# A change to a kernel

A Trainium2 kernel in Tile. Each change is traced through the code before it is run; then its result is given, and at the end why.

## The reference

~~~python
import numpy as np
import jax
import jax.numpy as jnp
def _softmax(x, axis=-1):
    return jax.nn.softmax(x, axis=axis)
def _gelu(x):
    return jax.nn.gelu(x, approximate=True)
def _silu(x):
    return jax.nn.silu(x)
def _sigmoid(x):
    return jax.nn.sigmoid(x)
def _layernorm(x, axis=-1, eps=1e-05):
    m = jnp.mean(x, axis=axis, keepdims=True)
    v = jnp.var(x, axis=axis, keepdims=True)
    return (x - m) / jnp.sqrt(v + eps)
def _scatter_add(tgt, idx, src, axis=0):
    return tgt.at[idx].add(src)
def _segment_sum(src, seg, n):
    return jax.ops.segment_sum(src, seg, n)
kernel_name = 'mk_seq_postln_d1_jaxref_r4_4009cc'
def setup_inputs(seed: int=0):
    np.random.seed(seed)
    _w = jnp.asarray
    def _L0_attn_setup():
        import jax, jax.numpy as jnp
        import numpy as np
        D_MODEL = 256
        NHEAD = 16
        HEAD_DIM = D_MODEL // NHEAD
        B, L = (4, 1024)
        LN_EPS = 1e-05
        def _retention(v, lam):
            def step(state, v_t):
                state = lam[None, :, None] * state + v_t
                return (state, state)
            v_l_first = jnp.swapaxes(v, 0, 1)
            init = jnp.zeros(v_l_first.shape[1:], dtype=v.dtype)
            _, states = jax.lax.scan(step, init, v_l_first)
            return jnp.swapaxes(states, 0, 1)
        key = jax.random.key(seed)
        ks = jax.random.split(key, 8)
        x = jax.random.normal(ks[0], (B, L, D_MODEL), dtype=jnp.float32)
        sin = jnp.zeros((L, HEAD_DIM), dtype=jnp.float32)
        cos = jnp.zeros((L, HEAD_DIM), dtype=jnp.float32)
        decay = jax.random.uniform(ks[1], (NHEAD, 2, 1), dtype=jnp.float32)
        scale = 0.02
        Wq = jax.random.normal(ks[2], (D_MODEL, D_MODEL), dtype=jnp.float32) * scale
        Wv = jax.random.normal(ks[3], (D_MODEL, D_MODEL), dtype=jnp.float32) * scale
        Wo = jax.random.normal(ks[4], (D_MODEL, D_MODEL), dtype=jnp.float32) * scale
        Wg = jax.random.normal(ks[5], (D_MODEL, D_MODEL), dtype=jnp.float32) * scale
        ln_g = jnp.ones((D_MODEL,), dtype=jnp.float32)
        ln_b = jnp.zeros((D_MODEL,), dtype=jnp.float32)
        return {'x': x, 'sin': sin, 'cos': cos, 'decay': decay, 'Wq': Wq, 'Wv': Wv, 'Wo': Wo, 'Wg': Wg, 'ln_g': ln_g, 'ln_b': ln_b}
    _L0_attn_in = _L0_attn_setup()
    def _L0_ffn_setup():
        import jax, jax.numpy as jnp
        import numpy as np
        TOP_K = 2
        N_EXPERTS = 8
        key = jax.random.key(seed)
        k_x, k_g, k_w1, k_w2 = jax.random.split(key, 4)
        B, S, d_in, d_hid, d_out, E = (8, 512, 256, 512, 256, N_EXPERTS)
        s_gate = float(np.sqrt(6.0 / (d_in + E)))
        s_w1 = float(np.sqrt(6.0 / (d_in + d_hid)))
        s_w2 = float(np.sqrt(6.0 / (d_hid + d_out)))
        x = jax.random.normal(k_x, (B, S, d_in), dtype=jnp.float32)
        gate_W = jax.random.uniform(k_g, (d_in, E), jnp.float32, -s_gate, s_gate)
        W1 = jax.random.uniform(k_w1, (E, d_in, d_hid), jnp.float32, -s_w1, s_w1)
        b1 = jnp.zeros((E, d_hid), jnp.float32)
        W2 = jax.random.uniform(k_w2, (E, d_hid, d_out), jnp.float32, -s_w2, s_w2)
        b2 = jnp.zeros((E, d_out), jnp.float32)
        return {'x': x, 'gate_W': gate_W, 'W1': W1, 'b1': b1, 'W2': W2, 'b2': b2}
    _L0_ffn_in = _L0_ffn_setup()
    _d = {'L0_attn_x': _L0_attn_in['x'], 'L0_attn_sin': _L0_attn_in['sin'], 'L0_attn_cos': _L0_attn_in['cos'], 'L0_attn_decay': _L0_attn_in['decay'], 'L0_attn_Wq': _L0_attn_in['Wq'], 'L0_attn_Wv': _L0_attn_in['Wv'], 'L0_attn_Wo': _L0_attn_in['Wo'], 'L0_attn_Wg': _L0_attn_in['Wg'], 'L0_attn_ln_g': _L0_attn_in['ln_g'], 'L0_attn_ln_b': _L0_attn_in['ln_b'], 'L0_ffn_gate_W': _L0_ffn_in['gate_W'], 'L0_ffn_W1': _L0_ffn_in['W1'], 'L0_ffn_b1': _L0_ffn_in['b1'], 'L0_ffn_W2': _L0_ffn_in['W2'], 'L0_ffn_b2': _L0_ffn_in['b2']}
    _x0 = _d['L0_attn_x']
    _d['L0_attn_x'] = jax.random.normal(jax.random.fold_in(jax.random.key(seed), 1), (2, 4096, 256), dtype=_x0.dtype)
    del _x0
    return _d
def reference(L0_attn_x, L0_attn_sin, L0_attn_cos, L0_attn_decay, L0_attn_Wq, L0_attn_Wv, L0_attn_Wo, L0_attn_Wg, L0_attn_ln_g, L0_attn_ln_b, L0_ffn_gate_W, L0_ffn_W1, L0_ffn_b1, L0_ffn_W2, L0_ffn_b2):
    def _L0_attn_ref(x, sin, cos, decay, Wq, Wv, Wo, Wg, ln_g, ln_b):
        import jax, jax.numpy as jnp
        import numpy as np
        D_MODEL = 256
        NHEAD = 16
        HEAD_DIM = D_MODEL // NHEAD
        B, L = (4, 1024)
        LN_EPS = 1e-05
        def _retention(v, lam):
            def step(state, v_t):
                state = lam[None, :, None] * state + v_t
                return (state, state)
            v_l_first = jnp.swapaxes(v, 0, 1)
            init = jnp.zeros(v_l_first.shape[1:], dtype=v.dtype)
            _, states = jax.lax.scan(step, init, v_l_first)
            return jnp.swapaxes(states, 0, 1)
        del sin, cos
        Bx, Lx, D = x.shape
        H = decay.shape[0]
        Dh = D // H
        q = (x @ Wq.T).reshape(Bx, Lx, H, Dh)
        v = (x @ Wv.T).reshape(Bx, Lx, H, Dh)
        lam = decay[:, 1, 0]
        state = _retention(v, lam)
        y = (q * state).reshape(Bx, Lx, D)
        mu = jnp.mean(y, axis=-1, keepdims=True)
        var = jnp.mean(jnp.square(y - mu), axis=-1, keepdims=True)
        y = (y - mu) * jax.lax.rsqrt(var + LN_EPS) * ln_g + ln_b
        gate = jax.nn.silu(x @ Wg.T)
        y = y * gate
        return y @ Wo.T
    def _L0_ffn_ref(x, gate_W, W1, b1, W2, b2):
        import jax, jax.numpy as jnp
        import numpy as np
        TOP_K = 2
        N_EXPERTS = 8
        E = W1.shape[0]
        d_in = x.shape[-1]
        d_out = W2.shape[-1]
        x_flat = x.reshape(-1, d_in)
        logits = x_flat @ gate_W
        gates = jax.nn.softmax(logits, axis=-1)
        tk_g, tk_i = jax.lax.top_k(gates, TOP_K)
        tk_g = tk_g / (jnp.sum(tk_g, axis=-1, keepdims=True) + 1e-08)
        cw = jnp.sum(jax.nn.one_hot(tk_i, E, dtype=x.dtype) * tk_g[..., None], axis=1)
        out = x_flat
        for e in range(E):
            h = jax.nn.relu(x_flat @ W1[e] + b1[e])
            out = out + cw[:, e:e + 1] * (h @ W2[e] + b2[e])
        return out.reshape(x.shape[:-1] + (d_out,))
    x = L0_attn_x
    x = _layernorm(x + _L0_attn_ref(x, L0_attn_sin, L0_attn_cos, L0_attn_decay, L0_attn_Wq, L0_attn_Wv, L0_attn_Wo, L0_attn_Wg, L0_attn_ln_g, L0_attn_ln_b), axis=-1)
    x = _layernorm(x + _L0_ffn_ref(x, L0_ffn_gate_W, L0_ffn_W1, L0_ffn_b1, L0_ffn_W2, L0_ffn_b2), axis=-1)
    return x
_drawn_inputs = setup_inputs
def setup_inputs(seed=0):
    import zlib
    import numpy as np
    out = dict(_drawn_inputs(seed))
    spreads = {'L0_attn_sin': (0.0, 0.1),
     'L0_attn_cos': (0.0, 0.1),
     'L0_attn_ln_g': (1.0, 0.6),
     'L0_attn_ln_b': (0.0, 0.57),
     'L0_ffn_b1': (0.0, 0.268),
     'L0_ffn_b2': (0.0, 0.1)}
    factors = {}
    for name, (base, spread) in spreads.items():
        noise = np.random.default_rng([zlib.crc32(name.encode()), seed]).standard_normal(out[name].shape)
        drawn = base * np.exp(spread * noise) if base else spread * noise
        out[name] = jnp.asarray(drawn.astype(out[name].dtype))
    for name, factor in factors.items():
        out[name] = (out[name] * factor).astype(out[name].dtype)
    return out
~~~

## The kernel

This version passes the check below.

~~~python
from contextlib import ExitStack
import concourse.bass as bass
import concourse.tile as tile
from concourse import mybir
from concourse.bass import ts
from concourse.masks import make_identity
from concourse._compat import with_exitstack
FP = mybir.dt.float32
AF = mybir.ActivationFunctionType
ALU = mybir.AluOpType
AX = mybir.AxisListType
P = 128
TB = 512
NT = TB // P
EPS = 1e-5
@with_exitstack
def kernel_body(
    ctx: ExitStack,
    tc: tile.TileContext,
    x: bass.AP,
    decay: bass.AP,
    wqT: bass.AP,
    wvT: bass.AP,
    wgT: bass.AP,
    woT: bass.AP,
    ln_g: bass.AP,
    ln_b: bass.AP,
    gate_w: bass.AP,
    w1: bass.AP,
    b1: bass.AP,
    w2: bass.AP,
    b2: bass.AP,
    out: bass.AP,
):
    nc = tc.nc
    B, L, D = x.shape
    H = decay.shape[0]
    E, _, F = w1.shape
    NC = D // P
    NF = F // P
    NB = B * L // TB
    BPS = L // TB
    DH = D // H
    xb = x.rearrange("b (n t p) d -> (b n) p t d", t=NT, p=P)
    ob = out.rearrange("b (n t p) d -> (b n) p t d", t=NT, p=P)
    const = ctx.enter_context(tc.tile_pool(name="const", bufs=1))
    work = ctx.enter_context(tc.tile_pool(name="work", bufs=2))
    small = ctx.enter_context(tc.tile_pool(name="small", bufs=2))
    ps_a = ctx.enter_context(tc.tile_pool(name="ps_a", bufs=3, space=bass.MemoryType.PSUM))
    ps_h = ctx.enter_context(tc.tile_pool(name="ps_h", bufs=3, space=bass.MemoryType.PSUM))
    ps_o = ctx.enter_context(tc.tile_pool(name="ps_o", bufs=2, space=bass.MemoryType.PSUM))
    x_tiles = {}
    def load_x(i):
        t = work.tile([P, NT, D], FP, tag="x", name=f"x_{i}", bufs=3)
        nc.sync.dma_start(out=t, in_=xb[i])
        x_tiles[i] = t
    load_x(0)
    def load_square(name, w):
        t = const.tile([P, NC, D], FP, tag=name, name=name)
        nc.sync.dma_start(out=t, in_=w.rearrange("(c p) o -> p c o", p=P))
        return t
    lam_row = const.tile([1, H], FP, tag="lam_row", name="lam_row")
    nc.scalar.dma_start(out=lam_row, in_=decay[:, 1, :].rearrange("h x -> x h"))
    wv_sb = load_square("wv_sb", wvT)
    wq_sb = load_square("wq_sb", wqT)
    wg_sb = load_square("wg_sb", wgT)
    wo_sb = load_square("wo_sb", woT)
    lng_sb = const.tile([P, NC], FP, tag="lng", name="lng_sb")
    nc.scalar.dma_start(out=lng_sb, in_=ln_g)
    lnb_sb = const.tile([P, NC], FP, tag="lnb", name="lnb_sb")
    nc.scalar.dma_start(out=lnb_sb, in_=ln_b)
    gw_sb = const.tile([P, NC, E], FP, tag="gw", name="gw_sb")
    nc.scalar.dma_start(out=gw_sb, in_=gate_w.rearrange("(c p) e -> p c e", p=P))
    b1_sb = const.tile([P, E * NF], FP, tag="b1", name="b1_sb")
    nc.scalar.dma_start(out=b1_sb, in_=b1)
    b2_sb = const.tile([E, D], FP, tag="b2", name="b2_sb")
    nc.scalar.dma_start(out=b2_sb, in_=b2)
    w1_sb, w2_sb = [], []
    for e in range(E):
        t = const.tile([P, NC, F], FP, tag=f"w1_{e}", name=f"w1_{e}")
        nc.scalar.dma_start(out=t, in_=w1[e].rearrange("(c p) f -> p c f", p=P))
        w1_sb.append(t)
        t = const.tile([P, NF, D], FP, tag=f"w2_{e}", name=f"w2_{e}")
        nc.scalar.dma_start(out=t, in_=w2[e].rearrange("(c p) d -> p c d", p=P))
        w2_sb.append(t)
    if NB > 1:
        load_x(1)
    ident = const.tile([P, P], FP, tag="ident", name="ident")
    make_identity(nc, ident)
    ones_d = const.tile([P, P], FP, tag="ones_d", name="ones_d")
    nc.vector.memset(ones_d, 1.0 / D)
    eps_sb = const.tile([P, 1], FP, tag="eps", name="eps_sb")
    nc.vector.memset(eps_sb, EPS)
    rank_sb = const.tile([P, NT, E], FP, tag="rank", name="rank_sb")
    for e in range(E):
        nc.vector.memset(rank_sb[:, :, e : e + 1], float(E - e))
    lam_ch = const.tile([1, H, DH], FP, tag="lam_ch", name="lam_ch")
    nc.vector.tensor_copy(lam_ch, lam_row.unsqueeze(2).broadcast_to([1, H, DH]))
    lam_flat = lam_ch.rearrange("x h d -> x (h d)")
    lam_ps = ps_a.tile([P, TB], FP, tag="pa", name="lam_ps")
    for c in range(NC):
        nc.tensor.transpose(lam_ps[:, c : c + 1], lam_flat[:, ts(c, P)], ident[:1, :1])
    lam_col = const.tile([P, NC], FP, tag="lam_col", name="lam_col")
    nc.vector.tensor_copy(lam_col, lam_ps[:, :NC])
    ones_t = const.tile([P, TB], FP, tag="ones_t", name="ones_t")
    nc.vector.memset(ones_t, 1.0)
    lam_sb = const.tile([P, NC, TB], FP, tag="lam", name="lam_sb")
    for c in range(NC):
        nc.vector.tensor_scalar_mul(lam_sb[:, c, :], ones_t, lam_col[:, c : c + 1])
    def rstd_of(var, name):
        n = var.shape[1]
        std = small.tile([P, n, 1], FP, tag="std", name=f"std_{name}")
        nc.scalar.activation(std, var, AF.Sqrt, bias=eps_sb)
        r = small.tile([P, n, 1], FP, tag="rstd", name=f"rstd_{name}")
        nc.vector.reciprocal(r, std)
        return r
    def layernorm_rows(src, dst, name):
        mv = small.tile([P, NT, 2], FP, tag="mv", name=f"mv_{name}")
        for t in range(NT):
            st = small.tile([P, 6], FP, tag="bnst", name=f"bnst_{name}_{t}", bufs=4)
            nc.vector.bn_stats(st, src[:, t, :])
            nc.vector.bn_aggr(mv[:, t, :], st)
        r = rstd_of(mv[:, :, 1:2], name)
        for t in range(NT):
            nc.vector.tensor_scalar(
                dst[:, t, :], src[:, t, :], mv[:, t, 0:1], r[:, t, :], ALU.subtract, ALU.mult
            )
    def columns_of(src, dst, name):
        for c in range(NC):
            pt = ps_a.tile([P, TB], FP, tag="pa", name=f"pt_{name}_{c}")
            for t in range(NT):
                nc.tensor.transpose(pt[:, ts(t, P)], src[:, t, ts(c, P)], ident)
            if c % 2 == 0:
                nc.vector.tensor_copy(dst[:, c, :], pt)
            else:
                nc.scalar.copy(dst[:, c, :], pt)
    def project(w, xT, o, name):
        ps = ps_a.tile([P, TB], FP, tag="pa", name=name)
        for c in range(NC):
            nc.tensor.matmul(
                ps, w[:, c, ts(o, P)], xT[:, c, :], start=(c == 0), stop=(c == NC - 1)
            )
        return ps
    def mean_over_channels(src, name):
        ps = ps_a.tile([P, TB], FP, tag="pa", name=name)
        for c in range(NC):
            nc.tensor.matmul(ps, ones_d, src[:, c, :], start=(c == 0), stop=(c == NC - 1))
        return ps
    states = {}
    routed = {}
    def attention(i):
        x_t = x_tiles.pop(i)
        xT = work.tile([P, NC, TB], FP, tag="xT", name=f"xT_{i}")
        columns_of(x_t, xT, f"x_{i}")
        yield
        state = work.tile([P, NC, TB], FP, tag="state", name=f"state_{i}")
        for o in range(NC):
            v_ps = project(wv_sb, xT, o, f"v_{i}_{o}")
            first = i % BPS == 0
            nc.vector.tensor_tensor_scan(
                state[:, o, :],
                lam_sb[:, o, :],
                v_ps,
                0.0 if first else states[i - 1][:, o, TB - 1 : TB],
                ALU.mult,
                ALU.add,
            )
        states[i] = state
        yield
        y = work.tile([P, NC, TB], FP, tag="y", name=f"y_{i}")
        for o in range(NC):
            q_ps = project(wq_sb, xT, o, f"q_{i}_{o}")
            nc.vector.tensor_tensor(y[:, o, :], q_ps, state[:, o, :], ALU.mult)
        yield
        gate = work.tile([P, NC, TB], FP, tag="gate", name=f"gate_{i}")
        for o in range(NC):
            g_ps = project(wg_sb, xT, o, f"g_{i}_{o}")
            nc.scalar.activation(gate[:, o, :], g_ps, AF.Sigmoid)
            nc.vector.tensor_tensor(gate[:, o, :], g_ps, gate[:, o, :], ALU.mult)
        yield
        mu_ps = mean_over_channels(y, f"mu_{i}")
        sq = work.tile([P, NC, TB], FP, tag="sq", name=f"sq_{i}", bufs=1)
        for c in range(NC):
            nc.vector.tensor_tensor(y[:, c, :], y[:, c, :], mu_ps, ALU.subtract)
            nc.gpsimd.tensor_tensor(sq[:, c, :], y[:, c, :], y[:, c, :], ALU.mult)
        yield
        var_ps = mean_over_channels(sq, f"var_{i}")
        rs = work.tile([P, TB], FP, tag="rs", name=f"rs_{i}", bufs=1)
        nc.scalar.activation(rs, var_ps, AF.Sqrt, bias=eps_sb)
        nc.vector.reciprocal(rs, rs)
        for c in range(NC):
            nc.vector.tensor_tensor(y[:, c, :], y[:, c, :], rs, ALU.mult)
            nc.vector.tensor_scalar(
                y[:, c, :], y[:, c, :], lng_sb[:, c : c + 1], lnb_sb[:, c : c + 1],
                ALU.mult, ALU.add,
            )
            nc.gpsimd.tensor_tensor(y[:, c, :], y[:, c, :], gate[:, c, :], ALU.mult)
        yield
        r = work.tile([P, NT, D], FP, tag="r", name=f"r_{i}", bufs=1)
        for t in range(NT):
            o_ps = ps_a.tile([P, TB], FP, tag="pa", name=f"ao_{i}_{t}")
            for c in range(NC):
                nc.tensor.matmul(
                    o_ps[:, :D], y[:, c, ts(t, P)], wo_sb[:, c, :],
                    start=(c == 0), stop=(c == NC - 1),
                )
            nc.vector.tensor_tensor(r[:, t, :], o_ps[:, :D], x_t[:, t, :], ALU.add)
        yield
        x1 = work.tile([P, NT, D], FP, tag="x1", name=f"x1_{i}")
        layernorm_rows(r, x1, f"a{i}")
        yield
        x1T = work.tile([P, NC, TB], FP, tag="x1T", name=f"x1T_{i}")
        columns_of(x1, x1T, f"x1_{i}")
        yield
        lg_ps = ps_a.tile([P, NT, E], FP, tag="pa", name=f"lg_{i}")
        for t in range(NT):
            for c in range(NC):
                nc.tensor.matmul(
                    lg_ps[:, t, :], x1T[:, c, ts(t, P)], gw_sb[:, c, :],
                    start=(c == 0), stop=(c == NC - 1),
                )
        def stat(name):
            return small.tile([P, NT, 1], FP, tag=name, name=f"{name}_{i}")
        def row(name):
            return small.tile([P, NT, E], FP, tag=name, name=f"{name}_{i}")
        def wide(s):
            return s.broadcast_to([P, NT, E])
        m = stat("m")
        nc.vector.tensor_reduce(m, lg_ps, AX.X, ALU.max)
        g = row("g")
        nc.vector.tensor_tensor(g, lg_ps, wide(m), ALU.subtract)
        nc.scalar.activation(g, g, AF.Exp)
        den = stat("den")
        nc.vector.tensor_reduce(den, g, AX.X, ALU.add)
        nc.vector.reciprocal(den, den)
        nc.vector.tensor_tensor(g, g, wide(den), ALU.mult)
        yield
        def largest(src, name):
            top = stat(f"top{name}")
            nc.vector.tensor_reduce(top, src, AX.X, ALU.max)
            eq = row(f"eq{name}")
            nc.vector.tensor_tensor(eq, src, wide(top), ALU.is_equal)
            nc.vector.tensor_tensor(eq, eq, rank_sb, ALU.mult)
            best = stat(f"best{name}")
            nc.vector.tensor_reduce(best, eq, AX.X, ALU.max)
            hot = row(f"hot{name}")
            nc.vector.tensor_tensor(hot, eq, wide(best), ALU.is_equal)
            return top, hot
        top1, hot1 = largest(g, "1")
        rest = row("rest")
        nc.vector.scalar_tensor_tensor(rest, hot1, -2.0, g, ALU.mult, ALU.add)
        top2, hot2 = largest(rest, "2")
        yield
        tot = stat("tot")
        nc.vector.tensor_tensor(tot, top1, top2, ALU.add)
        nc.vector.tensor_scalar_add(tot, tot, 1e-8)
        nc.vector.reciprocal(tot, tot)
        cw = row("cw")
        nc.vector.tensor_tensor(hot1, hot1, hot2, ALU.add)
        nc.vector.tensor_tensor(cw, g, hot1, ALU.mult)
        nc.vector.tensor_tensor(cw, cw, wide(tot), ALU.mult)
        ct_ps = ps_a.tile([E, TB], FP, tag="pa", name=f"ct_{i}")
        for t in range(NT):
            nc.tensor.transpose(ct_ps[:, ts(t, P)], cw[:, t, :], ident)
        cwT = small.tile([E, TB], FP, tag="cwT", name=f"cwT_{i}")
        nc.scalar.copy(cwT, ct_ps)
        yield
        acc = work.tile([P, NT, D], FP, tag="acc", name=f"acc_{i}")
        for t in range(NT):
            bb_ps = ps_a.tile([P, TB], FP, tag="pa", name=f"bb_{i}_{t}")
            nc.tensor.matmul(bb_ps[:, :D], cwT[:, ts(t, P)], b2_sb, start=True, stop=True)
            nc.vector.scalar_tensor_tensor(
                acc[:, t, :], x1[:, t, :], 2.0, bb_ps[:, :D], ALU.mult, ALU.add
            )
        routed[i] = (x1T, cw, acc)
    def expert_hidden(i, e, x1T):
        hT = work.tile([P, NF, TB], FP, tag="hT", name=f"hT_{i}_{e}")
        for f in range(NF):
            ph = ps_h.tile([P, TB], FP, tag="ph", name=f"ph_{i}_{e}_{f}")
            for c in range(NC):
                nc.tensor.matmul(
                    ph, w1_sb[e][:, c, ts(f, P)], x1T[:, c, :],
                    start=(c == 0), stop=(c == NC - 1),
                )
            k = e * NF + f
            nc.scalar.activation(hT[:, f, :], ph, AF.Relu, bias=b1_sb[:, k : k + 1])
        return hT
    def expert_out(i, e, hT, cw, acc):
        for t in range(NT):
            po = ps_o.tile([P, D], FP, tag="po", name=f"po_{i}_{e}_{t}")
            for f in range(NF):
                nc.tensor.matmul(
                    po, hT[:, f, ts(t, P)], w2_sb[e][:, f, :],
                    start=(f == 0), stop=(f == NF - 1),
                )
            nc.vector.scalar_tensor_tensor(
                acc[:, t, :], po, cw[:, t, e : e + 1], acc[:, t, :], ALU.mult, ALU.add
            )
        if e == E - 1:
            res = work.tile([P, NT, D], FP, tag="res", name=f"res_{i}")
            layernorm_rows(acc, res, f"f{i}")
            nc.sync.dma_start(out=ob[i], in_=res)
    for _ in attention(0):
        pass
    pending = None
    for i in range(NB):
        if i + 2 < NB:
            load_x(i + 2)
        ahead = attention(i + 1) if i + 1 < NB else iter(())
        x1T, cw, acc = routed.pop(i)
        for e in range(E):
            hT = expert_hidden(i, e, x1T)
            next(ahead, None)
            if pending is not None:
                expert_out(*pending)
            pending = (i, e, hT, cw, acc)
            next(ahead, None)
        for _ in ahead:
            pass
    expert_out(*pending)
def kernel(**inputs):
    import numpy as _np
    import concourse.bacc as _bacc
    import concourse.tile as _tile
    from concourse import mybir as _mybir
    from concourse.bass_utils import run_bass_kernel_spmd as _run
    a = {name[3:]: _np.asarray(v) for name, v in inputs.items()}
    def columns(v):
        return v.reshape(-1, P).T
    laid = {
        "x": a["attn_x"],
        "decay": a["attn_decay"],
        "wqT": a["attn_Wq"].T,
        "wvT": a["attn_Wv"].T,
        "wgT": a["attn_Wg"].T,
        "woT": a["attn_Wo"].T,
        "ln_g": columns(a["attn_ln_g"]),
        "ln_b": columns(a["attn_ln_b"]),
        "gate_w": a["ffn_gate_W"],
        "w1": a["ffn_W1"],
        "b1": columns(a["ffn_b1"]),
        "w2": a["ffn_W2"],
        "b2": a["ffn_b2"],
    }
    nc = _bacc.Bacc("TRN2", target_bir_lowering=False, num_devices=1)
    arrays, args = {}, []
    for name, v in laid.items():
        v = _np.ascontiguousarray(v)
        arrays[f"in_{name}_dram"] = v
        args.append(nc.dram_tensor(f"in_{name}_dram", v.shape, _mybir.dt.from_np(v.dtype), kind="ExternalInput").ap())
    args.append(nc.dram_tensor("out_0_dram", laid["x"].shape, _mybir.dt.float32, kind="ExternalOutput").ap())
    with _tile.TileContext(nc) as tc:
        kernel_body(tc, *args)
    r = _run(nc, [arrays], core_ids=[0])
    return r.results[0]["out_0_dram"]
~~~

## The check

Each version is built for the chip and then run in the instruction-level simulator with its race detector on. The run must end, and the outputs must be finite and agree with the reference within bounds. A version can fail by a data race, a semaphore race, a deadlock, NaN or inf, wrong values, a read of memory that it has not written, or a refusal by the build. The simulator fills memory that was never written with NaN and refuses most reads of bytes that still belong to an earlier tile. Tile gives a tile its slot at its first write; tiles of one tag take their slots in the order in which the code first writes them, while other ready work may be reordered; a deadlock over slots is found when the kernel is built.

## Change 1, to the kernel above

~~~diff
--- before.py
+++ after.py
@@ -2,17 +2,21 @@
 import concourse.bass as bass
 import concourse.tile as tile
 from concourse import mybir
-from concourse.bass import ts
+from concourse.bass import ds, ts
 from concourse.masks import make_identity
 from concourse._compat import with_exitstack
 FP = mybir.dt.float32
+I32 = mybir.dt.int32
 AF = mybir.ActivationFunctionType
 ALU = mybir.AluOpType
 AX = mybir.AxisListType
 P = 128
 TB = 512
 NT = TB // P
+SL = 256
+NS = SL // P
 EPS = 1e-5
+GROUPS = (12, 4)
 @with_exitstack
 def kernel_body(
     ctx: ExitStack,
@@ -41,11 +45,14 @@
     NB = B * L // TB
     BPS = L // TB
     DH = D // H
+    assert sum(GROUPS) == NB
     xb = x.rearrange("b (n t p) d -> (b n) p t d", t=NT, p=P)
     ob = out.rearrange("b (n t p) d -> (b n) p t d", t=NT, p=P)
     const = ctx.enter_context(tc.tile_pool(name="const", bufs=1))
     work = ctx.enter_context(tc.tile_pool(name="work", bufs=2))
     small = ctx.enter_context(tc.tile_pool(name="small", bufs=2))
+    slot = ctx.enter_context(tc.tile_pool(name="slot", bufs=2))
+    dram = ctx.enter_context(tc.tile_pool(name="dram", bufs=1, space=bass.MemoryType.DRAM))
     ps_a = ctx.enter_context(tc.tile_pool(name="ps_a", bufs=3, space=bass.MemoryType.PSUM))
     ps_h = ctx.enter_context(tc.tile_pool(name="ps_h", bufs=3, space=bass.MemoryType.PSUM))
     ps_o = ctx.enter_context(tc.tile_pool(name="ps_o", bufs=2, space=bass.MemoryType.PSUM))
@@ -54,46 +61,40 @@
         t = work.tile([P, NT, D], FP, tag="x", name=f"x_{i}", bufs=3)
         nc.sync.dma_start(out=t, in_=xb[i])
         x_tiles[i] = t
-    load_x(0)
     def load_square(name, w):
         t = const.tile([P, NC, D], FP, tag=name, name=name)
-        nc.sync.dma_start(out=t, in_=w.rearrange("(c p) o -> p c o", p=P))
+        nc.scalar.dma_start(out=t, in_=w.rearrange("(c p) o -> p c o", p=P))
         return t
+    load_x(0)
     lam_row = const.tile([1, H], FP, tag="lam_row", name="lam_row")
     nc.scalar.dma_start(out=lam_row, in_=decay[:, 1, :].rearrange("h x -> x h"))
     wv_sb = load_square("wv_sb", wvT)
     wq_sb = load_square("wq_sb", wqT)
     wg_sb = load_square("wg_sb", wgT)
-    wo_sb = load_square("wo_sb", woT)
     lng_sb = const.tile([P, NC], FP, tag="lng", name="lng_sb")
     nc.scalar.dma_start(out=lng_sb, in_=ln_g)
     lnb_sb = const.tile([P, NC], FP, tag="lnb", name="lnb_sb")
     nc.scalar.dma_start(out=lnb_sb, in_=ln_b)
+    load_x(1)
+    wo_sb = load_square("wo_sb", woT)
     gw_sb = const.tile([P, NC, E], FP, tag="gw", name="gw_sb")
     nc.scalar.dma_start(out=gw_sb, in_=gate_w.rearrange("(c p) e -> p c e", p=P))
-    b1_sb = const.tile([P, E * NF], FP, tag="b1", name="b1_sb")
-    nc.scalar.dma_start(out=b1_sb, in_=b1)
-    b2_sb = const.tile([E, D], FP, tag="b2", name="b2_sb")
-    nc.scalar.dma_start(out=b2_sb, in_=b2)
-    w1_sb, w2_sb = [], []
-    for e in range(E):
-        t = const.tile([P, NC, F], FP, tag=f"w1_{e}", name=f"w1_{e}")
-        nc.scalar.dma_start(out=t, in_=w1[e].rearrange("(c p) f -> p c f", p=P))
-        w1_sb.append(t)
-        t = const.tile([P, NF, D], FP, tag=f"w2_{e}", name=f"w2_{e}")
-        nc.scalar.dma_start(out=t, in_=w2[e].rearrange("(c p) d -> p c d", p=P))
-        w2_sb.append(t)
-    if NB > 1:
-        load_x(1)
     ident = const.tile([P, P], FP, tag="ident", name="ident")
     make_identity(nc, ident)
-    ones_d = const.tile([P, P], FP, tag="ones_d", name="ones_d")
-    nc.vector.memset(ones_d, 1.0 / D)
-    eps_sb = const.tile([P, 1], FP, tag="eps", name="eps_sb")
-    nc.vector.memset(eps_sb, EPS)
+    ones = const.tile([P, P], FP, tag="ones", name="ones")
+    nc.vector.memset(ones, 1.0)
+    tri = const.tile([P, P], FP, tag="tri", name="tri")
+    nc.gpsimd.affine_select(
+        out=tri, in_=ones, compare_op=ALU.is_gt, fill=0.0, base=0,
+        pattern=[[1, P]], channel_multiplier=-1,
+    )
+    half_neg = const.tile([P, NT, 1], FP, tag="half_neg", name="half_neg")
+    nc.vector.memset(half_neg, -0.5)
     rank_sb = const.tile([P, NT, E], FP, tag="rank", name="rank_sb")
     for e in range(E):
         nc.vector.memset(rank_sb[:, :, e : e + 1], float(E - e))
+    nc.vector.tensor_scalar_mul(lng_sb, lng_sb, 0.5)
+    nc.vector.tensor_scalar_mul(lnb_sb, lnb_sb, 0.5)
     lam_ch = const.tile([1, H, DH], FP, tag="lam_ch", name="lam_ch")
     nc.vector.tensor_copy(lam_ch, lam_row.unsqueeze(2).broadcast_to([1, H, DH]))
     lam_flat = lam_ch.rearrange("x h d -> x (h d)")
@@ -107,33 +108,55 @@
     lam_sb = const.tile([P, NC, TB], FP, tag="lam", name="lam_sb")
     for c in range(NC):
         nc.vector.tensor_scalar_mul(lam_sb[:, c, :], ones_t, lam_col[:, c : c + 1])
-    def rstd_of(var, name):
+    MAXS = 4 + 14
+    m_tab = const.tile([1, MAXS, E], FP, tag="m_tab", name="m_tab")
+    nc.gpsimd.iota(m_tab, [[1, MAXS], [0, E]], base=0, channel_multiplier=0,
+                   allow_small_or_imprecise_dtypes=True)
+    e_tab = const.tile([1, MAXS, E], FP, tag="e_tab", name="e_tab")
+    nc.gpsimd.iota(e_tab, [[0, MAXS], [1, E]], base=0, channel_multiplier=0,
+                   allow_small_or_imprecise_dtypes=True)
+    class Group:
+        def __init__(self, k, n_blocks):
+            self.k, self.n_blocks = k, n_blocks
+            self.cap = n_blocks * TB
+            self.dump = E * self.cap
+            rows = self.dump + SL
+            self.xs = dram.tile([rows, D], FP, tag=f"xs_{k}", name=f"xs_{k}")
+            self.ys = dram.tile([rows, D], FP, tag=f"ys_{k}", name=f"ys_{k}")
+            self.first = const.tile([P, E], FP, tag=f"first_{k}", name=f"first_{k}")
+            nc.gpsimd.iota(self.first, [[self.cap, E]], base=0, channel_multiplier=0,
+                           allow_small_or_imprecise_dtypes=True)
+            self.base = self.first
+            self.taken = const.tile([1, E], FP, tag=f"taken_{k}", name=f"taken_{k}")
+            nc.vector.memset(self.taken, 0.0)
+            self.off = const.tile([1, MAXS, E], FP, tag=f"off_{k}", name=f"off_{k}")
+            nc.vector.tensor_scalar(
+                self.off, m_tab, float(SL), float(-self.dump), ALU.mult, ALU.add
+            )
+    groups = [Group(k, n) for k, n in enumerate(GROUPS)]
+    place = {}
+    for gr in groups:
+        for j in range(gr.n_blocks):
+            place[len(place)] = (gr, j)
+    def rstd_of(var, name, eps=EPS):
         n = var.shape[1]
-        std = small.tile([P, n, 1], FP, tag="std", name=f"std_{name}")
-        nc.scalar.activation(std, var, AF.Sqrt, bias=eps_sb)
         r = small.tile([P, n, 1], FP, tag="rstd", name=f"rstd_{name}")
-        nc.vector.reciprocal(r, std)
+        nc.gpsimd.tensor_scalar(r, var, eps, 1.0, ALU.add, ALU.mult)
+        nc.gpsimd.tensor_tensor(r, r, half_neg[:, :n, :], ALU.pow)
         return r
-    def layernorm_rows(src, dst, name):
+    def row_stats(src, name):
         mv = small.tile([P, NT, 2], FP, tag="mv", name=f"mv_{name}")
         for t in range(NT):
             st = small.tile([P, 6], FP, tag="bnst", name=f"bnst_{name}_{t}", bufs=4)
-            nc.vector.bn_stats(st, src[:, t, :])
+            nc.vector.bn_stats(st, src(t))
             nc.vector.bn_aggr(mv[:, t, :], st)
-        r = rstd_of(mv[:, :, 1:2], name)
-        for t in range(NT):
-            nc.vector.tensor_scalar(
-                dst[:, t, :], src[:, t, :], mv[:, t, 0:1], r[:, t, :], ALU.subtract, ALU.mult
-            )
+        return mv
     def columns_of(src, dst, name):
         for c in range(NC):
             pt = ps_a.tile([P, TB], FP, tag="pa", name=f"pt_{name}_{c}")
             for t in range(NT):
                 nc.tensor.transpose(pt[:, ts(t, P)], src[:, t, ts(c, P)], ident)
-            if c % 2 == 0:
-                nc.vector.tensor_copy(dst[:, c, :], pt)
-            else:
-                nc.scalar.copy(dst[:, c, :], pt)
+            nc.scalar.copy(dst[:, c, :], pt)
     def project(w, xT, o, name):
         ps = ps_a.tile([P, TB], FP, tag="pa", name=name)
         for c in range(NC):
@@ -141,13 +164,9 @@
                 ps, w[:, c, ts(o, P)], xT[:, c, :], start=(c == 0), stop=(c == NC - 1)
             )
         return ps
-    def mean_over_channels(src, name):
-        ps = ps_a.tile([P, TB], FP, tag="pa", name=name)
-        for c in range(NC):
-            nc.tensor.matmul(ps, ones_d, src[:, c, :], start=(c == 0), stop=(c == NC - 1))
-        return ps
     states = {}
-    routed = {}
+    x1s, poss, wts = {}, {}, {}
+    slots = []
     def attention(i):
         x_t = x_tiles.pop(i)
         xT = work.tile([P, NC, TB], FP, tag="xT", name=f"xT_{i}")
@@ -167,7 +186,7 @@
             )
         states[i] = state
         yield
-        y = work.tile([P, NC, TB], FP, tag="y", name=f"y_{i}")
+        y = work.tile([P, NC, TB], FP, tag="y", name=f"y_{i}", bufs=1)
         for o in range(NC):
             q_ps = project(wq_sb, xT, o, f"q_{i}_{o}")
             nc.vector.tensor_tensor(y[:, o, :], q_ps, state[:, o, :], ALU.mult)
@@ -175,41 +194,63 @@
         gate = work.tile([P, NC, TB], FP, tag="gate", name=f"gate_{i}")
         for o in range(NC):
             g_ps = project(wg_sb, xT, o, f"g_{i}_{o}")
-            nc.scalar.activation(gate[:, o, :], g_ps, AF.Sigmoid)
-            nc.vector.tensor_tensor(gate[:, o, :], g_ps, gate[:, o, :], ALU.mult)
-        yield
-        mu_ps = mean_over_channels(y, f"mu_{i}")
-        sq = work.tile([P, NC, TB], FP, tag="sq", name=f"sq_{i}", bufs=1)
+            nc.scalar.activation(gate[:, o, :], g_ps, AF.Tanh, scale=0.5)
+            nc.vector.scalar_tensor_tensor(
+                gate[:, o, :], gate[:, o, :], 1.0, g_ps, ALU.add, ALU.mult
+            )
+        yield
+        yn = work.tile([P, NT, D], FP, tag="yn", name=f"yn_{i}", bufs=1)
+        yt = []
+        for t2 in range(NT // 2):
+            pt = ps_a.tile([P, 2, D], FP, tag="pa", name=f"yt_{i}_{t2}")
+            for u in range(2):
+                for c in range(NC):
+                    nc.tensor.transpose(
+                        pt[:, u, ts(c, P)], y[:, c, ts(2 * t2 + u, P)], ident
+                    )
+            yt.append(pt)
+        mv = row_stats(lambda t: yt[t // 2][:, t % 2, :], f"y{i}")
+        r = rstd_of(mv[:, :, 1:2], f"y{i}")
+        for t in range(NT):
+            nc.vector.tensor_scalar(
+                yn[:, t, :], yt[t // 2][:, t % 2, :], mv[:, t, 0:1], r[:, t, :],
+                ALU.subtract, ALU.mult,
+            )
+        yield
+        yg = work.tile([P, NC, TB], FP, tag="yg", name=f"yg_{i}", bufs=1)
         for c in range(NC):
-            nc.vector.tensor_tensor(y[:, c, :], y[:, c, :], mu_ps, ALU.subtract)
-            nc.gpsimd.tensor_tensor(sq[:, c, :], y[:, c, :], y[:, c, :], ALU.mult)
-        yield
-        var_ps = mean_over_channels(sq, f"var_{i}")
-        rs = work.tile([P, TB], FP, tag="rs", name=f"rs_{i}", bufs=1)
-        nc.scalar.activation(rs, var_ps, AF.Sqrt, bias=eps_sb)
-        nc.vector.reciprocal(rs, rs)
-        for c in range(NC):
-            nc.vector.tensor_tensor(y[:, c, :], y[:, c, :], rs, ALU.mult)
+            pt = ps_a.tile([P, TB], FP, tag="pa", name=f"yc_{i}_{c}")
+            for t in range(NT):
+                nc.tensor.transpose(pt[:, ts(t, P)], yn[:, t, ts(c, P)], ident)
+            nc.scalar.activation(
+                yg[:, c, :], pt, AF.Identity,
+                bias=lnb_sb[:, c : c + 1], scale=lng_sb[:, c : c + 1],
+            )
+            nc.gpsimd.tensor_tensor(yg[:, c, :], yg[:, c, :], gate[:, c, :], ALU.mult)
+        yield
+        rr = work.tile([P, NT, D], FP, tag="rr", name=f"rr_{i}", bufs=1)
+        for t2 in range(NT // 2):
+            o_ps = ps_a.tile([P, 2, D], FP, tag="pa", name=f"ao_{i}_{t2}")
+            for u in range(2):
+                for c in range(NC):
+                    nc.tensor.matmul(
+                        o_ps[:, u, :], yg[:, c, ts(2 * t2 + u, P)], wo_sb[:, c, :],
+                        start=(c == 0), stop=(c == NC - 1),
+                    )
+            nc.vector.tensor_tensor(
+                rr[:, 2 * t2 : 2 * t2 + 2, :], o_ps, x_t[:, 2 * t2 : 2 * t2 + 2, :], ALU.add
+            )
+        yield
+        x1 = work.tile([P, NT, D], FP, tag="x1", name=f"x1_{i}", bufs=NB)
+        mv = row_stats(lambda t: rr[:, t, :], f"a{i}")
+        r = rstd_of(mv[:, :, 1:2], f"a{i}")
+        for t in range(NT):
             nc.vector.tensor_scalar(
-                y[:, c, :], y[:, c, :], lng_sb[:, c : c + 1], lnb_sb[:, c : c + 1],
-                ALU.mult, ALU.add,
-            )
-            nc.gpsimd.tensor_tensor(y[:, c, :], y[:, c, :], gate[:, c, :], ALU.mult)
-        yield
-        r = work.tile([P, NT, D], FP, tag="r", name=f"r_{i}", bufs=1)
-        for t in range(NT):
-            o_ps = ps_a.tile([P, TB], FP, tag="pa", name=f"ao_{i}_{t}")
-            for c in range(NC):
-                nc.tensor.matmul(
-                    o_ps[:, :D], y[:, c, ts(t, P)], wo_sb[:, c, :],
-                    start=(c == 0), stop=(c == NC - 1),
-                )
-            nc.vector.tensor_tensor(r[:, t, :], o_ps[:, :D], x_t[:, t, :], ALU.add)
-        yield
-        x1 = work.tile([P, NT, D], FP, tag="x1", name=f"x1_{i}")
-        layernorm_rows(r, x1, f"a{i}")
-        yield
-        x1T = work.tile([P, NC, TB], FP, tag="x1T", name=f"x1T_{i}")
+                x1[:, t, :], rr[:, t, :], mv[:, t, 0:1], r[:, t, :], ALU.subtract, ALU.mult
+            )
+        x1s[i] = x1
+        yield
+        x1T = work.tile([P, NC, TB], FP, tag="x1T", name=f"x1T_{i}", bufs=1)
         columns_of(x1, x1T, f"x1_{i}")
         yield
         lg_ps = ps_a.tile([P, NT, E], FP, tag="pa", name=f"lg_{i}")
@@ -235,7 +276,7 @@
         nc.vector.reciprocal(den, den)
         nc.vector.tensor_tensor(g, g, wide(den), ALU.mult)
         yield
-        def largest(src, name):
+        def largest(src, name, hot):
             top = stat(f"top{name}")
             nc.vector.tensor_reduce(top, src, AX.X, ALU.max)
             eq = row(f"eq{name}")
@@ -243,81 +284,236 @@
             nc.vector.tensor_tensor(eq, eq, rank_sb, ALU.mult)
             best = stat(f"best{name}")
             nc.vector.tensor_reduce(best, eq, AX.X, ALU.max)
-            hot = row(f"hot{name}")
             nc.vector.tensor_tensor(hot, eq, wide(best), ALU.is_equal)
-            return top, hot
-        top1, hot1 = largest(g, "1")
+            return top
+        hot = small.tile([P, 2, NT, E], FP, tag="hot", name=f"hot_{i}")
+        top1 = largest(g, "1", hot[:, 0])
         rest = row("rest")
-        nc.vector.scalar_tensor_tensor(rest, hot1, -2.0, g, ALU.mult, ALU.add)
-        top2, hot2 = largest(rest, "2")
+        nc.vector.scalar_tensor_tensor(rest, hot[:, 0], -2.0, g, ALU.mult, ALU.add)
+        top2 = largest(rest, "2", hot[:, 1])
         yield
         tot = stat("tot")
         nc.vector.tensor_tensor(tot, top1, top2, ALU.add)
-        nc.vector.tensor_scalar_add(tot, tot, 1e-8)
+        nc.vector.tensor_scalar(tot, tot, 1e-8, 2.0, ALU.add, ALU.mult)
         nc.vector.reciprocal(tot, tot)
-        cw = row("cw")
-        nc.vector.tensor_tensor(hot1, hot1, hot2, ALU.add)
-        nc.vector.tensor_tensor(cw, g, hot1, ALU.mult)
-        nc.vector.tensor_tensor(cw, cw, wide(tot), ALU.mult)
-        ct_ps = ps_a.tile([E, TB], FP, tag="pa", name=f"ct_{i}")
-        for t in range(NT):
-            nc.tensor.transpose(ct_ps[:, ts(t, P)], cw[:, t, :], ident)
-        cwT = small.tile([E, TB], FP, tag="cwT", name=f"cwT_{i}")
-        nc.scalar.copy(cwT, ct_ps)
-        yield
-        acc = work.tile([P, NT, D], FP, tag="acc", name=f"acc_{i}")
-        for t in range(NT):
-            bb_ps = ps_a.tile([P, TB], FP, tag="pa", name=f"bb_{i}_{t}")
-            nc.tensor.matmul(bb_ps[:, :D], cwT[:, ts(t, P)], b2_sb, start=True, stop=True)
-            nc.vector.scalar_tensor_tensor(
-                acc[:, t, :], x1[:, t, :], 2.0, bb_ps[:, :D], ALU.mult, ALU.add
-            )
-        routed[i] = (x1T, cw, acc)
-    def expert_hidden(i, e, x1T):
-        hT = work.tile([P, NF, TB], FP, tag="hT", name=f"hT_{i}_{e}")
-        for f in range(NF):
-            ph = ps_h.tile([P, TB], FP, tag="ph", name=f"ph_{i}_{e}_{f}")
-            for c in range(NC):
-                nc.tensor.matmul(
-                    ph, w1_sb[e][:, c, ts(f, P)], x1T[:, c, :],
-                    start=(c == 0), stop=(c == NC - 1),
+        wt = small.tile([P, 2, NT, 1], FP, tag="wt", name=f"wt_{i}", bufs=NB)
+        nc.vector.tensor_tensor(wt[:, 0], top1, tot, ALU.mult)
+        nc.vector.tensor_tensor(wt[:, 1], top2, tot, ALU.mult)
+        wts[i] = wt
+        gr, j = place[i]
+        taken = row("took")
+        nc.vector.tensor_tensor(taken, hot[:, 0], hot[:, 1], ALU.add)
+        upto = small.tile([P, NT + 1, E], FP, tag="upto", name=f"upto_{i}")
+        nc.vector.memset(upto[:, 0, :], 0.0)
+        for t in range(NT):
+            nc.vector.tensor_tensor(upto[:, t + 1, :], upto[:, t, :], taken[:, t, :], ALU.add)
+        n_ps = ps_a.tile([P, NT + 1, E], FP, tag="pa", name=f"n_{i}")
+        nc.tensor.matmul(n_ps, ones, upto, start=True, stop=False)
+        nc.tensor.matmul(n_ps[:, :NT, :], tri, taken, start=False, stop=True)
+        at = row("at")
+        nc.vector.tensor_tensor(
+            at, n_ps[:, :NT, :], gr.base.unsqueeze(1).broadcast_to([P, NT, E]), ALU.add
+        )
+        base = small.tile([P, E], FP, tag=f"base", name=f"base_{i}")
+        nc.vector.tensor_tensor(base, n_ps[:, NT, :], gr.base, ALU.add)
+        gr.base = base
+        nc.vector.tensor_tensor(
+            hot, hot, at.unsqueeze(1).broadcast_to([P, 2, NT, E]), ALU.mult
+        )
+        pos = small.tile([P, 2, NT, 1], I32, tag="pos", name=f"pos_{i}", bufs=NB)
+        with nc.allow_low_precision(reason="row numbers are whole and below 2 ** 24"):
+            for k in range(2):
+                nc.vector.tensor_reduce(pos[:, k], hot[:, k], AX.X, ALU.add)
+        poss[i] = pos
+        for t in range(NT):
+            for k in range(2):
+                nc.gpsimd.indirect_dma_start(
+                    out=gr.xs,
+                    out_offset=bass.IndirectOffsetOnAxis(ap=pos[:, k, t, :], axis=0),
+                    in_=x1s[i][:, t, :],
+                    in_offset=None,
                 )
-            k = e * NF + f
-            nc.scalar.activation(hT[:, f, :], ph, AF.Relu, bias=b1_sb[:, k : k + 1])
-        return hT
-    def expert_out(i, e, hT, cw, acc):
-        for t in range(NT):
-            po = ps_o.tile([P, D], FP, tag="po", name=f"po_{i}_{e}_{t}")
+        yield
+        schedule(gr, j)
+    def schedule(gr, j):
+        last = j == gr.n_blocks - 1
+        before = max(0, 4 * j - 7)
+        n = 4 * gr.n_blocks + 7 - before if last else max(0, 4 * (j + 1) - 7) - before
+        if n == 0:
+            return
+        name = f"{gr.k}_{j}"
+        def vec(tag, dtype=FP):
+            return small.tile([1, E], dtype, tag=f"s_{tag}", name=f"{tag}_{name}")
+        def tab(tag):
+            return small.tile([1, MAXS, E], FP, tag=f"s_{tag}", name=f"{tag}_{name}")[:, :n, :]
+        def wide(v):
+            return v.unsqueeze(1).broadcast_to([1, n, E])
+        rows = vec("rows", I32)
+        nc.vector.scalar_tensor_tensor(
+            rows, gr.base[:1, :], float(SL - 1 if last else 0), gr.first[:1, :],
+            ALU.add, ALU.subtract,
+        )
+        full = vec("full", I32)
+        nc.vector.tensor_single_scalar(full, rows, SL.bit_length() - 1, ALU.logical_shift_right)
+        free = vec("free")
+        nc.vector.tensor_tensor(free, full, gr.taken, ALU.subtract)
+        upto = vec("upto")
+        nc.vector.tensor_tensor_scan(upto, ones[:1, :E], free, 0.0, ALU.mult, ALU.add)
+        below = vec("below")
+        nc.vector.tensor_tensor(below, upto, free, ALU.subtract)
+        got = tab("got")
+        nc.vector.tensor_tensor(got, wide(below), m_tab[:, :n, :], ALU.is_le)
+        past = tab("past")
+        nc.vector.tensor_tensor(past, wide(upto), m_tab[:, :n, :], ALU.is_le)
+        nc.vector.tensor_tensor(got, got, past, ALU.subtract)
+        row = vec("row")
+        nc.vector.tensor_tensor(row, gr.taken, below, ALU.subtract)
+        nc.vector.scalar_tensor_tensor(
+            row, row, float(SL), gr.first[:1, :], ALU.mult, ALU.add
+        )
+        if not last:
+            took = vec("take")
+            nc.vector.tensor_reduce(took, got.rearrange("x m e -> x e m"), AX.X, ALU.add)
+            nc.vector.tensor_tensor(gr.taken, gr.taken, took, ALU.add)
+        nc.vector.tensor_tensor(past, wide(row), gr.off[:, :n, :], ALU.add)
+        nc.vector.tensor_tensor(past, past, got, ALU.mult)
+        at = small.tile([1, MAXS, 1], FP, tag="s_at", name=f"at_{name}")[:, :n, :]
+        nc.vector.tensor_reduce(at, past, AX.X, ALU.add)
+        plan = small.tile([1, 2, MAXS, 1], I32, tag="s_plan", name=f"plan_{name}")
+        nc.vector.tensor_scalar_add(plan[:, 0, :n, :], at, float(gr.dump))
+        nc.vector.tensor_tensor(got, got, e_tab[:, :n, :], ALU.mult)
+        with nc.allow_low_precision(reason="expert numbers"):
+            nc.vector.tensor_reduce(plan[:, 1, :n, :], got, AX.X, ALU.add)
+        for m in range(n):
+            slots.append((gr, f"{name}_{m}", plan, m))
+    def load_slot(s):
+        gr, name, plan, m = s
+        row = nc.values_load(
+            plan[0:1, 0, m, :], engines=[mybir.EngineType.SP],
+            min_val=0, max_val=gr.dump,
+        )
+        e = nc.values_load(
+            plan[0:1, 1, m, :], engines=[mybir.EngineType.SP], min_val=0, max_val=E - 1
+        )
+        w1_t = slot.tile([P, NC, F], FP, tag="w1", name=f"w1_{name}")
+        nc.sync.dma_start(
+            out=w1_t, in_=w1[ds(e, 1)].rearrange("o (c p) f -> p (o c) f", p=P)
+        )
+        xg = slot.tile([P, NS, D], FP, tag="xg", name=f"xg_{name}")
+        nc.sync.dma_start(out=xg, in_=gr.xs[ds(row, SL), :].rearrange("(t p) d -> p t d", p=P))
+        b1_t = slot.tile([P, NF], FP, tag="b1", name=f"b1_{name}")
+        nc.sync.dma_start(out=b1_t, in_=b1[:, ds(e * NF, NF)])
+        w2_t = slot.tile([P, NF, D], FP, tag="w2", name=f"w2_{name}")
+        nc.sync.dma_start(
+            out=w2_t, in_=w2[ds(e, 1)].rearrange("o (c p) d -> p (o c) d", p=P)
+        )
+        b2_t = slot.tile([P, 1, D], FP, tag="b2", name=f"b2_{name}")
+        nc.sync.dma_start(out=b2_t, in_=b2[ds(e, 1)].partition_broadcast(P))
+        return gr, name, row, xg, w1_t, b1_t, w2_t, b2_t
+    def slot_hidden(s):
+        gr, name, row, xg, w1_t, b1_t, w2_t, b2_t = s
+        xgT = slot.tile([P, NC, SL], FP, tag="xgT", name=f"xgT_{name}")
+        pt = ps_h.tile([P, NC, SL], FP, tag="ph", name=f"xt_{name}")
+        for c in range(NC):
+            for t in range(NS):
+                nc.tensor.transpose(pt[:, c, ts(t, P)], xg[:, t, ts(c, P)], ident)
+        nc.vector.tensor_copy(xgT, pt)
+        hT = slot.tile([P, NF, SL], FP, tag="hT", name=f"hT_{name}")
+        for f2 in range(NF // 2):
+            ph = ps_h.tile([P, 2, SL], FP, tag="ph", name=f"ph_{name}_{f2}")
+            for u in range(2):
+                f = 2 * f2 + u
+                for c in range(NC):
+                    nc.tensor.matmul(
+                        ph[:, u, :], w1_t[:, c, ts(f, P)], xgT[:, c, :],
+                        start=(c == 0), stop=(c == NC - 1),
+                    )
+                nc.scalar.activation(
+                    hT[:, f, :], ph[:, u, :], AF.Relu, bias=b1_t[:, f : f + 1]
+                )
+        return gr, name, row, hT, w2_t, b2_t
+    def slot_out(s):
+        gr, name, row, hT, w2_t, b2_t = s
+        y = slot.tile([P, NS, D], FP, tag="ysl", name=f"ysl_{name}")
+        po = ps_o.tile([P, NS, D], FP, tag="po", name=f"po_{name}")
+        for t in range(NS):
             for f in range(NF):
                 nc.tensor.matmul(
-                    po, hT[:, f, ts(t, P)], w2_sb[e][:, f, :],
+                    po[:, t, :], hT[:, f, ts(t, P)], w2_t[:, f, :],
                     start=(f == 0), stop=(f == NF - 1),
                 )
-            nc.vector.scalar_tensor_tensor(
-                acc[:, t, :], po, cw[:, t, e : e + 1], acc[:, t, :], ALU.mult, ALU.add
-            )
-        if e == E - 1:
-            res = work.tile([P, NT, D], FP, tag="res", name=f"res_{i}")
-            layernorm_rows(acc, res, f"f{i}")
-            nc.sync.dma_start(out=ob[i], in_=res)
-    for _ in attention(0):
-        pass
-    pending = None
+        nc.vector.tensor_tensor(y, po, b2_t.broadcast_to([P, NS, D]), ALU.add)
+        nc.sync.dma_start(out=gr.ys[ds(row, SL), :].rearrange("(t p) d -> p t d", p=P), in_=y)
+    def combine(i):
+        gr, _ = place[i]
+        x1, pos, wt = x1s[i], poss[i], wts[i]
+        acc = work.tile([P, NT, D], FP, tag="acc", name=f"acc_{i}", bufs=1)
+        for t in range(NT):
+            for k in range(2):
+                yk = work.tile([P, D], FP, tag=f"y{k}", name=f"y{k}_{i}_{t}", bufs=3)
+                nc.gpsimd.indirect_dma_start(
+                    out=yk,
+                    out_offset=None,
+                    in_=gr.ys,
+                    in_offset=bass.IndirectOffsetOnAxis(ap=pos[:, k, t, :], axis=0),
+                )
+                nc.vector.scalar_tensor_tensor(
+                    acc[:, t, :], yk, wt[:, k, t, :], (x1 if k == 0 else acc)[:, t, :],
+                    ALU.mult, ALU.add,
+                )
+            yield
+        mv = row_stats(lambda t: acc[:, t, :], f"f{i}")
+        r = rstd_of(mv[:, :, 1:2], f"f{i}", EPS / 4)
+        for t in range(NT):
+            nc.vector.tensor_scalar(
+                x1[:, t, :], acc[:, t, :], mv[:, t, 0:1], r[:, t, :], ALU.subtract, ALU.mult
+            )
+        nc.sync.dma_start(out=ob[i], in_=x1)
+        yield
+    ready = []
+    hidden = []
+    left = {gr.k: 4 * gr.n_blocks + 7 for gr in groups}
+    def slot_steps():
+        if slots:
+            s = load_slot(slots.pop(0))
+            hidden.append(slot_hidden(s))
+            yield
+        if len(hidden) == 2 or (hidden and not slots):
+            s = hidden.pop(0)
+            slot_out(s)
+            gr = s[0]
+            left[gr.k] -= 1
+            if left[gr.k] == 0:
+                ready.extend(combine(i) for i in place if place[i][0] is gr)
+            yield
+    def some_combining(n):
+        for _ in range(n):
+            while ready:
+                if next(ready[0], "end") is None:
+                    break
+                ready.pop(0)
     for i in range(NB):
         if i + 2 < NB:
             load_x(i + 2)
-        ahead = attention(i + 1) if i + 1 < NB else iter(())
-        x1T, cw, acc = routed.pop(i)
-        for e in range(E):
-            hT = expert_hidden(i, e, x1T)
-            next(ahead, None)
-            if pending is not None:
-                expert_out(*pending)
-            pending = (i, e, hT, cw, acc)
-            next(ahead, None)
-        for _ in ahead:
+        n_slots = min(len(slots), 6)
+        n_steps = 13
+        done = 0
+        for step, _ in enumerate(attention(i)):
+            while done < (step + 1) * n_slots // n_steps:
+                for _ in slot_steps():
+                    pass
+                done += 1
+                some_combining(4)
+        while done < n_slots:
+            for _ in slot_steps():
+                pass
+            done += 1
+            some_combining(4)
+    while slots or hidden:
+        for _ in slot_steps():
             pass
-    expert_out(*pending)
+        some_combining(6)
+    some_combining(1000)
 def kernel(**inputs):
     import numpy as _np
     import concourse.bacc as _bacc
~~~

### Trace

1. The diff, hunk by hunk.
 - Header: `ds`, `I32`, `SL = 256`, `NS = 2`, `GROUPS = (12, 4)`.
 - Pools: `slot` (2 buffers) and `dram` (1) are added.
 - Loads: the squares move to the scalar queue; resident `w1_sb`/`w2_sb`/`b1_sb`/`b2_sb` go.
 - Constants: `tri`, `half_neg`, halved `lng_sb`/`lnb_sb`, `m_tab`, `e_tab`.
 - `Group`: DRAM tiles `xs`, `ys` of `E*cap + SL` rows, plus `first`, `taken`, `off`.
 - Norms: `rstd_of` by GpSimd pow; `row_stats` replaces `layernorm_rows`.
 - Attention: tanh gate, transposed layernorm `yn`/`yg`, paired `o_ps`, `x1` with 16 buffers.
 - Routing: `hot`, `wt`, `pos`, prefix counts in `n_ps`, scatters into `gr.xs`.
 - `schedule`, `load_slot`, `slot_hidden`, `slot_out`, `combine` and a new main loop.

2. Is the algebra kept? The gate `(tanh(g/2)+1)*g` is 2·silu(g), and gain and bias are halved, so the product is unchanged. `tot` is doubled in `attention`, so in `combine` `acc` is `x1 + sum/2`, half of the reference's `2*x1 + sum`; `EPS / 4` matches half scale. The values agree.

3. Are the row numbers right? `tri[p, j]` keeps one where j − p > 0, so `tri.T @ taken` counts earlier partitions. `upto[:, t]` sums earlier tiles, and `ones` sums it over partitions. The first matmul starts the whole `[P, 5, 8]` output and the second adds onto the first four groups of 8 columns, whose bits are set. Adding `gr.base` and masking with `hot` gives one distinct row per token and choice. Experts start at `e*cap`, and cap is 12·512 = 6144 or 2048. The sums are whole numbers below 2^24, which the Trainium skill gives as the exact range of VectorE's fp32 arithmetic.

4. Does `n` stay within `MAXS = 18`? Group 0: j = 0 gives 0, j = 1 gives 1, j = 2 gives 5 − 1 = 4, j = 11 gives 55 − 37 = 18. Group 1: j = 3 gives 23 − 5 = 18. Totals are 55 and 23, equal to `left`. Before the last block, at least 4(j+1) − 7 whole slots exist, so those slots are full. At the last block, rounding up yields at most 4n + 7 real slots. The table bound holds.

5. Can the two `s_plan` buffers deadlock? Attention has 12 yields, and `n_steps` is 13. After block 11, 18 slots wait; blocks 12 and 13 take 6 each. In block 14 five are loaded by step 11, since 12·6//13 = 5; then `schedule` writes plan 1_2 into the buffer of plan 0_11, whose 18th slot is loaded afterwards in the code. That later `values_load` is on SP and depends only on plan 0_11's old writes; nothing before it on SP needs plan 1_2. Other ready work may be moved ahead of the blocked VectorE write, so no cycle is visible.

6. Do the `slot` buffers rotate? Call 1 leaves one hidden entry, call 2 makes two and issues `slot_out` of the first, call 3 loads the third into the first's `w2`, `b2` and `hT` places, whose readers were issued already. The slots close.

7. PSUM: 3 + 3 + 2 banks as before. `yt` holds two of three `pa` tiles until `yn` is written, then both release. `xt` is 2·256 fp32 = 2 KiB, one bank; `po` is 2·256 fp32, one bank. GpSimd reads `mv`, `yg`, `gate`, `r` only, all SBUF. For SBUF, `x1` takes 64 KiB, other `work` tags about 66, `slot` about 38, `const` about 20, `small` under 10: near 198 of 208 KiB usable.

8. Who orders DRAM accesses? The scatters and the `ds(row, SL)` reads name one tile `gr.xs`, and `ys` likewise, so Tile's tracking orders them as conflicting accesses. `out=ob[i], in_=x1` follows the in-place write to `x1`. No unordered pair is seen.

9. Who writes every byte of `gr.xs` before `load_slot` reads it? The only writers are
 `nc.gpsimd.indirect_dma_start(out=gr.xs, ...)`,
 one row per token and choice. No memset or clearing DMA touches `xs`. The reader is
 `in_=gr.xs[ds(row, SL), :]`,
 always 256 rows. For a slot of j = 1 or 2 all 256 rows are filled, by step 4. The last schedule adds `SL - 1` before the shift, so an expert with, say, 1500 rows gets its sixth slot covering rows 1280 to 1535; rows 1500 to 1535 have no writer.

10. Could counts be multiples of 256 everywhere? Only by chance in all eight experts. Even then the spare slots remain: with zero partial slots, 7 of the 55 have all-zero `got`, so `at` is 0 and `plan` becomes `gr.dump`. That reads `xs[dump : dump+256]`, which no scatter can reach because real rows end below `E*cap`. With 7 spares used up, partial slots exist instead. Thus either padding rows or dump rows are read unwritten in each group, whatever the routing.

11. Does that content stay harmless? Values after the load go to `nc.tensor.transpose(pt[:, c, ts(t, P)], xg[:, t, ts(c, P)], ident)`. A transpose with identity is a matmul per the Trainium skill's tensor engine page; whether NaN spreads to neighbours there is not stated for the simulator. Otherwise each token stays in its own column, and padding rows of `ys` are never gathered by `pos`. That protects the output at best; the load itself still takes never-written bytes, filled with NaN, and puts NaN on the way.

12. Weighing. Arithmetic, slot counts, buffer rotation and PSUM close. The fault certain on every schedule is the read of never-written rows of `xs` by the final slots of group 0. It should surface as a read of unwritten memory; NaN on the way is the neighbouring label, and a pass remains possible only if DRAM scratch is spared that rule.

Verdict before the run: it reads memory that it has not written, or goes out of bounds (chance of passing: 17 in 100).

### Result

The version produced NaN or inf.

~~~text
NonfiniteError: xs_0_136 has 2560 nan elements, 3.90625%
~~~

## Trying a fix

Step 9 found this fault. `xs_0_136` is a 256-row read of group 0's `xs`: 2560 NaN elements at 3.90625% make 65536 in all, or 256 rows of `D` = 256, with 10 rows unwritten. A partial slot fits. A repair must write every row of `xs`, padding and dump, before the scatters.

~~~diff
--- before.py
+++ after.py
@@ -116,4 +116,6 @@
     nc.gpsimd.iota(e_tab, [[0, MAXS], [1, E]], base=0, channel_multiplier=0,
                    allow_small_or_imprecise_dtypes=True)
+    blank = const.tile([P, 1, D], FP, tag="blank", name="blank")
+    nc.vector.memset(blank, 0.0)
     class Group:
         def __init__(self, k, n_blocks):
@@ -123,4 +125,10 @@
             rows = self.dump + SL
             self.xs = dram.tile([rows, D], FP, tag=f"xs_{k}", name=f"xs_{k}")
+            for lo in range(0, rows, self.cap):
+                hi = min(lo + self.cap, rows)
+                nc.sync.dma_start(
+                    out=self.xs[lo:hi, :].rearrange("(t p) d -> p t d", p=P),
+                    in_=blank.broadcast_to([P, (hi - lo) // P, D]),
+                )
             self.ys = dram.tile([rows, D], FP, tag=f"ys_{k}", name=f"ys_{k}")
             self.first = const.tile([P, E], FP, tag=f"first_{k}", name=f"first_{k}")
~~~

Nine DMAs per group cover all `E * cap + SL` rows with zeros, and the overlapping scatters are ordered after them, so padding and dump rows are finite in every slot. The `blank` tile adds 1 KiB per partition to the near 198 KiB of step 7. Remaining risks are the repeated SBUF source of the DMA, and the gathers from `gr.ys`, which name a tile with unwritten gaps although `pos` picks only written rows. Passing is more likely than not. Chance of passing: 77 in 100.

The patched version passed the check.

The pass confirms that the unwritten rows of `xs` were the fault, and that the gaps in `ys` do not trip the check; it was not run on a chip. The patch cures the fault, but more widely than needed: "must write every row" is false, since only rows that a slot reads need it, and padding cleared after the scatters but before the load would serve.

## Why change 1 failed

The rule comes from the check: memory never written is filled with NaN, and a read that meets NaN or inf, as here the load from `xs`, can fail a version. Before the change no expert read scratch in DRAM: `expert_hidden` took `x1T`, which `columns_of` writes whole.

On a chip the rows would hold stale bytes. Padding rows of `ys` are never gathered by `pos`, so finite bytes are harmless. Whether stale NaN or inf would spread through the identity transpose to real tokens was not run.

The trace in hindsight. Steps 9 and 10 decided it, and they hold. The check reported the NaN rather than an unwritten read, the surfacing that step 12 named second. Step 7 is wrong that GpSimd reads `mv`, `yg`, `gate` and `r` only: it also reads, among others, `half_neg` in `rstd_of` and `ones` in `affine_select`, and its indirect DMAs read `pos`, `x1` and `gr.ys`. No operand of GpSimd is in PSUM, so its conclusion that GpSimd does not touch PSUM stands. The result settles the doubt in step 12 whether DRAM scratch is spared the rule: it is not. It leaves open step 11's question whether NaN crosses tokens in the transpose. The plan-buffer argument of step 5 rests on reordering of ready work; the patched version leaves that tag unchanged and builds.

To carry over. When a change reads scattered rows back in fixed-size slots, check who writes the padding rows of the last partial slot and the rows behind the dummy slots before the load that reads them.
